# A change to a kernel

A Trainium2 kernel in raw Bass. Each change is traced through the code before it is run; then its result is given, and at the end why.

## The inputs

The reference program's inputs, by name, type and shape:

~~~text
x: float32 [128, 64, 128]
ctx_1024: float32 [128, 64, 128]
cond_1024: float32 [128, 128]
L0_xcond_Wq: float32 [128, 128]
L0_xcond_bq: float32 [128]
L0_xcond_Wkv: float32 [128, 256]
L0_xcond_bkv: float32 [256]
L0_xcond_Wp: float32 [128, 128]
L0_xcond_bp: float32 [128]
L0_xcond_Wss_q: float32 [128, 256]
L0_xcond_bss_q: float32 [256]
L0_xcond_Wss_kv: float32 [128, 256]
L0_xcond_bss_kv: float32 [256]
~~~

## The kernel

This version passes the check below. Parts that the changes do not touch are left out, as marked.

~~~python
import concourse.bass as bass
from concourse import mybir
from contextlib import ExitStack
def cross_attention_kernel(
    nc: bass.Bass,
    x: bass.AP,
    ctx_in: bass.AP,
    cond: bass.AP,
    Wq: bass.AP,
    bq: bass.AP,
    Wkv: bass.AP,
    bkv: bass.AP,
# ... lines 13 to 19 left out
):
# ... lines 21 to 25 left out
    B, L, H = x.shape
    NH = 16
    DH = H // NH
    EPS = 1e-5
    SCALE = float(DH) ** -0.5
    P = 128
    HP = NH // 2
    R = 2 * DH
    NP = 4
    GB = 2 * NP
    COLS = GB * L
    GROUPS = B // GB
    Q_TERMS = [0, 0, 0, 1, 1, 2]
    K_TERMS = [0, 1, 2, 0, 1, 0]
    TERMS = len(Q_TERMS)
    SROWS = TERMS * R
    AROWS = SROWS + 4
    NEWTON = 3
    LINKS = 4 + 3 * NEWTON
    MAGIC = 0x5F3759DF
    RING = 3
    LAG = 3
    VC = 32
    x_g = x.rearrange("(g n b) s h -> g (b s) n h", n=NP, b=2)
    c_g = ctx_in.rearrange("(g n b) s h -> g (b s) n h", n=NP, b=2)
    o_g = out.rearrange("(g n b) s h -> g (b s) n h", n=NP, b=2)
    ctx = ExitStack()
    with ctx:
# ... lines 54 to 59 left out
        wp = sb("wp", [P, H])
        wq_r = sb("wq_r", [P, H])
        wk_r = sb("wk_r", [P, H])
        wss = sb("wss", [P, 2, 2 * H])
        row_bss = sb("row_bss", [1, 2, 2 * H])
        row_bq = sb("row_bq", [1, H])
        row_bkv = sb("row_bkv", [1, 2 * H])
        row_bq_r = sb("row_bq_r", [1, H])
        row_bk_r = sb("row_bk_r", [1, H])
        bp_all = sb("bp_all", [P, H])
        ones_row = sb("ones_row", [1, P])
        ident = sb("ident", [P, P])
        ident_b = sb("ident_b", [P, P], bf16)
        head_ones = sb("head_ones", [2 * 64, GB, 2, L], bf16)
        cnd = sb("cnd", [P, H])
        sig = sb("sig", [P, H])
        sil = sb("sil", [P, H])
        silT = sb("silT", [P, B])
        ada = sb("ada", [P, 4, B])
        fb = sb("fb", [P, 3, B])
        X = sb("X", [P, RING, NP, H])
        C = sb("C", [P, RING, NP, H])
        XB = sb("XB", [P, RING, NP, H])
# ... lines 83 to 88 left out
        XN = sb("XN", [P, 2 * NP, H])
        xT = sb("xT", [P, COLS])
        cT = sb("cT", [P, COLS])
        qk = sb("qk", [P, 2, COLS])
        qk_res = sb("qk_res", [P, 2, COLS])
        parts = sb("parts", [P, 2, 3, COLS], bf16)
        kspread = sb("kspread", [P, 3, GB, 2, L], bf16)
        QS = [sb(f"QS{i}", [P, HP, COLS], bf16) for i in range(RING)]
        KS = [sb(f"KS{i}", [P, HP, GB, 2 * L], bf16) for i in range(RING)]
        VB = [sb(f"VB{i}", [P, GB, HP, VC]) for i in range(RING)]
        nmax = sb("nmax", [P, 2, HP, NP])
        nmax_b = sb("nmax_b", [P, 2, 2 * HP * NP], bf16)
        nmaxT = sb("nmaxT", [P, P], bf16)
        E = sb("E", [P, 2, COLS])
        U = sb("U", [P, 2, COLS])
        rden = sb("rden", [P, 2, NP * 4, 2])
        ON = sb("ON", [P, NP, 2, 4, 2, DH])
        OT = sb("OT", [P, COLS])
        Y = sb("Y", [P, NP, H])
        def bank(name):
# ... lines 109 to 116 stand in the diff
        ident_zero = sem("ident_zero")
        ident_ready = sem("ident_ready")
        ones_ready = sem("ones_ready")
        zeros_ready = sem("zeros_ready")
        kones_in = sem("kones_in")
# ... lines 122 to 124 left out
        silT_done = sem("silT_done")
        silT_ready = sem("silT_ready")
# ... lines 127 to 130 left out
        x_in, c_in, y_out, m_in = sem("x_in"), sem("c_in"), sem("y_out"), sem("m_in")
        q_in = [sem(f"q_in{i}") for i in range(3)]
        k_in = [sem(f"k_in{i}") for i in range(3)]
        bstat_ready, meanvar_ready = [sem("bstat_ready0"), sem("bstat_ready1")], sem("meanvar_ready")
        root = [sem(f"root{i}") for i in range(LINKS)]
        xn_ready, cn_ready, xb_ready = sem("xn_ready"), sem("cn_ready"), sem("xb_ready")
        s_done = [sem(f"s_done{j}") for j in range(HP)]
        max_done = [sem(f"max_done{j}") for j in range(HP)]
        nmax_hi, nmax_lo = sem("nmax_hi"), sem("nmax_lo")
        mT_done, mT_ready = sem("mT_done"), sem("mT_ready")
        xT_done, cT_done = sem("xT_done"), sem("cT_done")
        xT_ready, cT_ready = sem("xT_ready"), sem("cT_ready")
        q_done, k_done, v_done = sem("q_done"), sem("k_done"), sem("v_done")
        q_ready, k_ready, v_ready = sem("q_ready"), sem("k_ready"), sem("v_ready")
        hi_ready = [sem("q_hi"), sem("k_hi")]
        res_ready = [sem("q_res"), sem("k_res")]
        mid_ready = [sem("q_mid"), sem("k_mid")]
        lo_ready = [sem("q_lo"), sem("k_lo")]
        kspread_ready = [sem(f"kspread_ready{i}") for i in range(3)]
        st_done = [sem(f"st_done{j}") for j in range(HP)]
        exp_done = [sem(f"exp_done{j}") for j in range(HP)]
        pv_done = [sem(f"pv_done{j}") for j in range(HP)]
        u_ready = [sem("u_ready0"), sem("u_ready1")]
        ut_done = [sem("ut_done0"), sem("ut_done1")]
        rden_ready = [sem("rden_ready0"), sem("rden_ready1")]
        on_ready = [sem("on_ready0"), sem("on_ready1")]
# ... lines 157 to 171 stand in the diff
            return (t - 1, slot - LAG, 1) if slot >= LAG else (t - 2, slot - LAG + HP, 2)
        def valued(t, slot):
            return attended(t, slot - 1) if slot else (t - 2, HP - LAG - 1, 2)
        def by_batch(ap):
            return ap.rearrange("p (b s) -> p b s", b=GB)
        def per_batch(src, g):
            return src[:, bass.ds(g * GB, GB)].unsqueeze(2).to_broadcast([P, GB, L])
        def used_up(eng, i, part, t):
            if i == 0:
                eng.wait_ge(q_in[part], 16 * Q_TERMS.count(part) * (t + 1))
            else:
                eng.wait_ge(kspread_ready[part], t + 1)
        block = ctx.enter_context(nc.Block())
        @block.sync
        def _(sp):
            sp.dma_start(cnd[:, :], cond).then_inc(cond_in, 16)
            sp.dma_start(wss[:, 0, :], Wss_q).then_inc(w_in, 16)
            sp.dma_start(wss[:, 1, :], Wss_kv).then_inc(w_in, 16)
            sp.dma_start(row_bss[:, 0, :], bss_q.unsqueeze(0)).then_inc(w_in, 16)
            sp.dma_start(row_bss[:, 1, :], bss_kv.unsqueeze(0)).then_inc(w_in, 16)
            sp.dma_start(X[:, 0], x_g[0]).then_inc(x_in, 16)
            sp.dma_start(C[:, 0], c_g[0]).then_inc(c_in, 16)
            sp.dma_start(wq[:, :], Wq).then_inc(w_in, 16)
            sp.dma_start(wkv[:, :], Wkv).then_inc(w_in, 16)
            sp.dma_start(wp[:, :], Wp).then_inc(w_in, 16)
            sp.dma_start(row_bq[:, :], bq.unsqueeze(0)).then_inc(w_in, 16)
            sp.dma_start(row_bkv[:, :], bkv.unsqueeze(0)).then_inc(w_in, 16)
            sp.dma_start(bp_all[:, :], bp.partition_broadcast(P)).then_inc(w_in, 16)
            sp.wait_ge(ones_ready, 2)
            for i in range(RING):
# ... lines 202 to 225 stand in the diff
            sp.wait_ge(y_out, 16 * GROUPS)
            sp.wait_ge(kones_in, 16 * 4 * RING)
        @block.gpsimd
        def _(pool):
            nc.gpsimd.memset(ident[:, :], 0.0).then_inc(ident_zero, 1)
            nc.gpsimd.memset(ident_b[:, :], 0.0).then_inc(ident_zero, 1)
            pool.wait_ge(ident_zero, 2)
            for m in (ident, ident_b):
# ... lines 234 to 246 stand in the diff
                        nc.gpsimd.tensor_tensor(parts[:, i, 2, :], qk_res[:, i, :], parts[:, i, 1, :],
                                                ALU.subtract).then_inc(lo_ready[i], 1)
                    new = (ring + 1) % RING
                    if late:
                        pool.wait_ge(y_ready, t - 1)
                    nc.gpsimd.tensor_tensor(XB[:, new], X[:, new],
                                            bp_all[:, :].unsqueeze(1).to_broadcast([P, NP, H]),
                                            ALU.add).then_inc(xb_ready, 1)
            steps(pool, step)
        @block.scalar
        def _(act):
            act.wait_ge(cond_in, 16)
            nc.scalar.activation(sig[:, :], cnd[:, :], ACT.Exp, scale=-1.0).then_inc(cond_exp, 1)
            def normalise(g, ring, inputs, n0, ready):
                for n in range(NP):
                    ins = nc.scalar.activation(XN[:, n0 + n, :], inputs[:, ring, n, :], ACT.Identity,
                                               bias=shift[:, n0 + n:n0 + n + 1], scale=rstd[:, n0 + n:n0 + n + 1])
                ins.then_inc(ready, 1)
            def exp(g, j, prev):
                act.wait_ge(st_done[j], g + 1)
                if j >= 2:
                    act.wait_ge(pv_done[j - 2], g + 1)
                elif prev:
                    act.wait_ge(pv_done[j + 6], g)
                nc.scalar.activation(E[:, j % 2, :], T_ps[j % 2][:, :], ACT.Exp, scale=SCALE).then_inc(exp_done[j], 1)
            def unnormalised(g, half, prev):
# ... lines 273 to 289 stand in the diff
                        used_up(act, i, 0, t)
                    nc.scalar.activation(parts[:, i, 0, :], qk[:, i, :], ACT.Copy).then_inc(hi_ready[i], 1)
                def middle(i):
                    act.wait_ge(res_ready[i], t + 2)
                    if maxima:
                        used_up(act, i, 1, t)
                    nc.scalar.activation(parts[:, i, 1, :], qk_res[:, i, :], ACT.Copy).then_inc(mid_ready[i], 1)
                def exp_of_slot(slot):
# ... lines 298 to 342 stand in the diff
                            ins = nc.scalar.activation(
                                v_dst[64 * h2:64 * h2 + 64, :, b, :, h2 * DH:(h2 + 1) * DH],
# ... lines 345 to 361 stand in the diff
            nc.vector.memset(ones_row[:, :], 1.0).then_inc(ones_ready, 1)
            nc.vector.memset(head_ones[:, :, :, :].bitcast(fp32), 0.0).then_inc(cond_dve, 1)
            for v in VB:
                nc.vector.memset(v[:, :, :, :], 0.0).then_inc(cond_dve, 1)
            dve.wait_ge(cond_dve, 1 + RING)
            nc.vector.memset(head_ones[0:HP, :, 0, :], 1.0)
            nc.vector.memset(head_ones[64:64 + HP, :, 1, :], 1.0).then_inc(ones_ready, 1)
            for v in VB:
                nc.vector.memset(v[0:64, :, :, R:R + 1], 1.0)
                nc.vector.memset(v[64:128, :, :, R + 1:R + 2], 1.0).then_inc(cond_dve, 1)
            dve.wait_ge(cond_dve, 1 + 2 * RING)
            nc.vector.memset(kspread[:, :, :, :, :].bitcast(fp32), 0.0).then_inc(zeros_ready, 1)
            dve.wait_ge(w_in, 16 * N_W)
            for dst, src in ((wq_r, wq[:, :]), (wk_r, wkv[:, 0:H]), (row_bq_r, row_bq[:, :]),
                             (row_bk_r, row_bkv[:, 0:H])):
                ins = nc.vector.tensor_copy(dst[:, :].rearrange("i (r hp) -> i r hp", r=R),
                                            src.rearrange("i (hp r) -> i r hp", r=R))
# ... lines 379 to 381 left out
            dve.wait_ge(cond_dve, 2 + 2 * RING)
            nc.vector.reciprocal(sig[:, :], sig[:, :]).then_inc(cond_dve, 1)
# ... lines 384 to 396 stand in the diff
            def row_stats(g, ring, inputs, arrived, n0):
                dve.wait_ge(arrived, 16 * (g + 1))
                for n in range(NP):
                    ins = nc.vector.bn_stats(bstat[:, n0 + n, :], inputs[:, ring, n, :])
# ... lines 401 to 407 stand in the diff
                for n in range(2 * NP):
                    ins = nc.vector.bn_aggr(meanvar[:, n, :], bstat[:, n, :])
                ins.then_inc(meanvar_ready, 1)
            def root_link(g, i):
                i32 = mybir.dt.int32
                dve.wait_ge(meanvar_ready if i == 0 else root[i - 1], g + 1)
                if i == 0:
                    ins = nc.vector.tensor_scalar(var_eps[:, :], meanvar[:, :, 1], EPS, None, ALU.add)
                elif i == 1:
                    ins = nc.vector.tensor_scalar(newton[:, 0, :].bitcast(i32), var_eps[:, :].bitcast(i32), 1, None,
                                                  ALU.logical_shift_right)
                elif i == 2:
                    ins = nc.vector.tensor_scalar(rstd[:, :].bitcast(i32), newton[:, 0, :].bitcast(i32),
                                                  -1.0, float(MAGIC), ALU.mult, ALU.add)
                elif i == LINKS - 1:
                    ins = nc.vector.scalar_tensor_tensor(shift[:, :], meanvar[:, :, 0], -1.0, rstd[:, :],
                                                         ALU.mult, ALU.mult)
                elif i % 3 == 0:
                    ins = nc.vector.tensor_tensor(newton[:, 0, :], rstd[:, :], rstd[:, :], ALU.mult)
                elif i % 3 == 1:
                    ins = nc.vector.scalar_tensor_tensor(newton[:, 1, :], newton[:, 0, :], -0.5, var_eps[:, :],
                                                         ALU.mult, ALU.mult)
                else:
# ... lines 431 to 449 stand in the diff
                        dve.wait_ge(hi_ready[i], t + 1)
                        dve.wait_ge(res_ready[i], t + 1)
                    nc.vector.tensor_tensor(by_batch(qk[:, i, :]), by_batch(src[:, :]),
                                            per_batch(fb[:, i, :], t + 1), ALU.add).then_inc(ready, 1)
                def spread(part, ready):
                    dve.wait_ge(ready[1], t + 2)
                    if maxima:
                        dve.wait_ge(k_in[part], 16 * K_TERMS.count(part) * (t + 1))
                    for h2 in range(2):
                        p = slice(64 * h2, 64 * h2 + 64)
                        ins = nc.vector.tensor_copy(kspread[p, part, :, h2, :], by_batch(parts[p, 1, part, :]))
                    ins.then_inc(kspread_ready[part], 1)
                def maximum(j):
                    dve.wait_ge(s_done[j], t + 1)
                    if j == 0 and early:
                        dve.wait_ge(nmax_lo, t)
                    nc.vector.tensor_reduce(nmax[:, :, j, :].rearrange("p h n -> p n h"),
# ... lines 467 to 473 stand in the diff
                    if since(t, 3):
                        dve.wait_ge(ot_done, t - 2)
                    for h in range(2):
                        ins = nc.vector.tensor_tensor(
                            ON[:, :, half, :, h, :],
                            src[:, :, h * DH:(h + 1) * DH].rearrange("p (n j) d -> p n j d", n=NP),
# ... lines 480 to 549 stand in the diff
                        dve.wait_ge(mT_done, t)
                    flat = nmax[:, :, :, :].rearrange("p h j n -> p (h j n)")
                    nc.vector.tensor_copy(nmax_b[:, 0, :], flat).then_inc(nmax_hi, 1)
                    dve.wait_ge(nmax_hi, t + 1)
                    nc.vector.tensor_tensor(nmax_b[:, 1, :], flat, nmax_b[:, 0, :],
                                            ALU.subtract).then_inc(nmax_lo, 1)
                if late:
                    dve.wait_ge(yp_done, t - 1)
# ... lines 558 to 576 stand in the diff
            ins.then_inc(ada_done, 1)
            pe.wait_ge(ada_ready, 1)
# ... lines 579 to 585 stand in the diff
            pe.wait_ge(fb_ready, 1)
            def scores_k(g, ring, j, prev):
                if j >= 2:
                    pe.wait_ge(exp_done[j - 2], g + 1)
                elif prev:
                    pe.wait_ge(exp_done[j + 6], g)
                for b in range(GB):
                    ins = nc.tensor.matmul(T_ps[j % 2][:, b * L:(b + 1) * L], KS[ring][0:AROWS, j, b, :],
                                           QS[ring][0:AROWS, j, b * L:(b + 1) * L], start=True, stop=True)
# ... lines 595 to 608 stand in the diff
                    elif early:
                        pe.wait_ge(max_done[j + 6], t)
                    for b in range(2):
                        for n in range(NP):
                            c = (2 * n + b) * L
                            ins = nc.tensor.matmul(
                                S_ps[j % 2][64 * b:64 * b + 64, n * 2 * L:(n + 1) * 2 * L],
# ... lines 616 to 726 stand in the diff
_OUTS = [((128, 64, 128), 'float32')]
def kernel(**inputs):
# ... lines 729 to 745 left out
~~~

## The check

Each version is built for the chip and then run in the instruction-level simulator with its race detector on. The run must end, and the outputs must be finite and agree with the reference within bounds. A version can fail by a data race, a semaphore race, a deadlock, NaN or inf, wrong values, a read of memory that it has not written, or a refusal by the build. The simulator fills memory that was never written with NaN and refuses most reads of bytes that still belong to an earlier tile. The race detector takes semaphore waits and drains, with what follows from them, as order. Queue order serves between TensorE's matmuls and transposes, except in the row-tile case below; on another engine it does not order a compute instruction's write after an earlier compute instruction's read, whatever the distance. It also counts as data races, when nothing orders them, two engines on one PSUM bank and 32-partition quadrant, reads included; two matmuls from different row tiles of one tiling mode into one bank and quadrant; and two Pool instructions in which different Q7 cores both read or both write the same 16 partitions, the cores being counted from each operand's start partition. A wait on an engine's compute instruction covers its earlier compute instructions. Most reads of SBUF or PSUM bytes last written under another tensor's name are refused, padding included.

## Change 1, to the kernel above

~~~diff
--- before.py
+++ after.py
@@ -109,8 +109,10 @@
             return ctx.enter_context(nc.psum_tensor(name, [P, 512], fp32))
         S_ps = [bank("S0"), bank("S1")]
         T_ps = [bank("T0"), bank("T1")]
-        O_ps = [bank("O0"), bank("O1")]
-        M_ps = [bank("M0"), bank("M1")]
+        O_ps = bank("O")
+        A_ps = bank("bankA")
+        B_ps = bank("bankB")
+        C_ps = bank("bankC")
         w_in = sem("w_in")
         w_ready = sem("w_ready")
         cond_in = sem("cond_in")
@@ -157,15 +159,16 @@
         ot_done, ot_ready, yp_done, y_ready = sem("ot_done"), sem("ot_ready"), sem("yp_done"), sem("y_ready")
         N_W = 10
         def steps(eng, step):
-            first, last = 3, 3 + (GROUPS - 2 - 3) // RING * RING
-            for t in range(-1, first):
-                step(t, t % RING, stats=True, prep=True, maxima=t >= 0, early=t >= 1, late=t >= 2)
-            with eng.Fori(first, last, RING) as t:
+            first, last = 3, 3 + (GROUPS - 3 - 3) // RING * RING
+            for t in range(-2, first):
+                step(t, t % RING, load=True, norm=True, prep=t >= -1, maxima=t >= 0, early=t >= 1, late=t >= 2)
+            with eng.Fori(first, last - RING + 1, RING) as t:
                 for i in range(RING):
-                    step(t + i, (first + i) % RING, stats=True, prep=True, maxima=True, early=True, late=True)
+                    step(t + i, (first + i) % RING, load=True, norm=True, prep=True, maxima=True, early=True,
+                         late=True)
             for t in range(last, GROUPS + 2):
-                step(t, t % RING, stats=t + 2 < GROUPS, prep=t + 1 < GROUPS, maxima=t < GROUPS,
-                     early=t - 1 < GROUPS, late=True)
+                step(t, t % RING, load=t + 3 < GROUPS, norm=t + 2 < GROUPS, prep=t + 1 < GROUPS,
+                     maxima=t < GROUPS, early=t - 1 < GROUPS, late=True)
         def since(t, n):
             return not isinstance(t, int) or t >= n
         def attended(t, slot):
@@ -202,24 +205,33 @@
                 for r in range(4):
                     sp.dma_start(KS[i][SROWS + r:SROWS + r + 1, :, :, :],
                                  head_ones[64 * (r % 2):64 * (r % 2) + HP, :, :, :]).then_inc(kones_in, 16)
-            def step(t, ring, stats, prep, maxima, early, late):
+            def step(t, ring, load, norm, prep, maxima, early, late):
+                stacked, drained = (t + 2, t - 1) if isinstance(t, int) else (sp.snap(t + 2), sp.snap(t - 1))
                 if since(t, 3):
                     sp.wait_ge(y_ready, t - 2)
                     sp.dma_start(o_g[t - 3], Y[:, :, :]).then_inc(y_out, 16)
-                if stats:
-                    if since(t, 1):
-                        sp.wait_ge(xb_ready, t)
-                    sp.dma_start(X[:, (ring + 2) % RING], x_g[t + 2]).then_inc(x_in, 16)
-                    sp.dma_start(C[:, (ring + 2) % RING], c_g[t + 2]).then_inc(c_in, 16)
+                if early:
+                    sp.wait_ge(mT_ready, t)
+                    sp.dma_start(QS[(ring - 1) % RING][SROWS:AROWS, :, :], nmaxT[:, :]).then_inc(m_in, 16)
+                if load:
+                    if since(t, 0):
+                        sp.wait_ge(xb_ready, t + 1)
+                    sp.dma_start(X[:, ring], x_g[t + 3]).then_inc(x_in, 16)
+                    sp.dma_start(C[:, ring], c_g[t + 3]).then_inc(c_in, 16)
                 if prep:
                     if late:
-                        sp.wait_ge(st_done[HP - 1], t - 1)
+                        sp.wait_ge(st_done[HP - 1], drained)
                     for part in range(3):
-                        sp.wait_ge(kspread_ready[part], t + 2)
+                        sp.wait_ge(kspread_ready[part], stacked)
                         for term in range(TERMS):
                             if K_TERMS[term] == part:
                                 sp.dma_start(KS[(ring + 1) % RING][term * R:(term + 1) * R, :, :, :],
                                              kspread[:, part, :, :, :]).then_inc(k_in[part], 16)
+                        sp.wait_ge((hi_ready, mid_ready, lo_ready)[part][0], stacked)
+                        for term in range(TERMS):
+                            if Q_TERMS[term] == part:
+                                sp.dma_start(QS[(ring + 1) % RING][term * R:(term + 1) * R, :, :],
+                                             parts[:, 0, part, :]).then_inc(q_in[part], 16)
             steps(sp, step)
             sp.wait_ge(y_ready, GROUPS)
             sp.dma_start(o_g[GROUPS - 1], Y[:, :, :]).then_inc(y_out, 16)
@@ -234,13 +246,13 @@
                 nc.gpsimd.affine_select(out=m[:, :], in_=m[:, :], compare_op=ALU.not_equal, fill=1.0, base=0,
                                         pattern=[[-1, P]], channel_multiplier=1).then_inc(ident_ready, 1)
             pool.wait_ge(w_in, 16 * N_W)
-            def step(t, ring, stats, prep, maxima, early, late):
-                if prep:
-                    for i in range(2):
+            def step(t, ring, load, norm, prep, maxima, early, late):
+                if prep:
+                    for i in (1, 0):
                         pool.wait_ge(hi_ready[i], t + 2)
                         nc.gpsimd.tensor_tensor(qk_res[:, i, :], qk[:, i, :], parts[:, i, 0, :],
                                                 ALU.subtract).then_inc(res_ready[i], 1)
-                    for i in range(2):
+                    for i in (1, 0):
                         pool.wait_ge(mid_ready[i], t + 2)
                         if maxima:
                             used_up(pool, i, 2, t)
@@ -273,17 +285,9 @@
                 act.wait_ge(pv_done[4 * half + 3], g + 1)
                 if prev:
                     act.wait_ge(ut_done[half], g)
-                nc.scalar.activation(U[:, half, :], O_ps[half][:, :], ACT.Copy).then_inc(u_ready[half], 1)
-            act.wait_ge(root[-1], 1)
-            normalise(0, 0, X, 0, xn_ready)
-            normalise(0, 0, C, NP, cn_ready)
-            def step(t, ring, stats, prep, maxima, early, late):
+                nc.scalar.activation(U[:, half, :], O_ps[:, :], ACT.Copy).then_inc(u_ready[half], 1)
+            def step(t, ring, load, norm, prep, maxima, early, late):
                 new = (ring + 1) % RING
-                def q_stack(part):
-                    for term in range(TERMS):
-                        if Q_TERMS[term] == part:
-                            act.dma_start(QS[new][term * R:(term + 1) * R, :, :],
-                                          parts[:, 0, part, :]).then_inc(q_in[part], 16)
                 def first(i):
                     act.wait_ge((q_ready, k_ready)[i], t + 2)
                     if maxima:
@@ -298,45 +302,40 @@
                     g, j, behind = attended(t, slot)
                     if early if behind == 1 else late:
                         exp(g, j, since(t, behind + 1))
+                exp_of_slot(0)
                 if early:
                     act.wait_ge(mT_done, t)
                     if late:
                         act.wait_ge(m_in, 16 * (t - 1))
-                    nc.scalar.activation(nmaxT[:, :], M_ps[1][:, 0:P // 2].bitcast(bf16),
+                    nc.scalar.activation(nmaxT[:, :], B_ps[:, 0:P // 2].bitcast(bf16),
                                          ACT.Copy).then_inc(mT_ready, 1)
-                    act.wait_ge(mT_ready, t)
-                    act.dma_start(QS[(ring - 1) % RING][SROWS:AROWS, :, :], nmaxT[:, :]).then_inc(m_in, 16)
-                exp_of_slot(0)
-                if late:
-                    unnormalised(t - 2, 0, since(t, 3))
                 exp_of_slot(1)
+                if prep:
+                    first(1)
                 exp_of_slot(2)
                 if prep:
                     first(0)
-                    if late:
-                        act.wait_ge(st_done[HP - 1], t - 1)
-                    act.wait_ge(hi_ready[0], t + 2)
-                    q_stack(0)
                 exp_of_slot(3)
-                if prep:
-                    first(1)
                 if late:
                     unnormalised(t - 2, 1, since(t, 3))
                 if prep:
+                    middle(1)
+                exp_of_slot(4)
+                if norm:
+                    act.wait_ge(root[-1], t + 3)
+                    if prep:
+                        act.wait_ge(cT_done, t + 2)
+                    normalise(t + 2, (ring + 2) % RING, C, NP, cn_ready)
+                if prep:
                     middle(0)
-                exp_of_slot(4)
-                if prep:
-                    act.wait_ge(mid_ready[0], t + 2)
-                    q_stack(1)
                 exp_of_slot(5)
                 if prep:
-                    middle(1)
                     act.wait_ge(v_done, t + 2)
                     if not maxima:
                         act.wait_ge(zeros_ready, 1)
                     if late:
                         act.wait_ge(pv_done[HP - 1], t - 1)
-                    v_src = M_ps[0][:, :].rearrange("p (n hp h2 d) -> p n hp h2 d", n=NP, hp=HP, h2=2)
+                    v_src = A_ps[:, :].rearrange("p (n hp h2 d) -> p n hp h2 d", n=NP, hp=HP, h2=2)
                     v_dst = VB[new][:, :, :, :].rearrange("p (n b) hp c -> p n b hp c", b=2)
                     for b in range(2):
                         for h2 in range(2):
@@ -345,17 +344,13 @@
                                 v_src[64 * b:64 * b + 64, :, :, h2, :], ACT.Copy)
                     ins.then_inc(v_ready, 1)
                 exp_of_slot(6)
-                if stats:
-                    act.wait_ge(root[-1], t + 3)
-                    act.wait_ge(xT_done, t + 2)
+                if norm:
+                    if prep:
+                        act.wait_ge(xT_done, t + 2)
                     normalise(t + 2, (ring + 2) % RING, X, 0, xn_ready)
                 exp_of_slot(7)
-                if prep:
-                    act.wait_ge(lo_ready[0], t + 2)
-                    q_stack(2)
-                if stats:
-                    act.wait_ge(cT_done, t + 2)
-                    normalise(t + 2, (ring + 2) % RING, C, NP, cn_ready)
+                if early:
+                    unnormalised(t - 1, 0, late)
             steps(act, step)
         @block.vector
         def _(dve):
@@ -384,13 +379,13 @@
             dve.wait_ge(cond_dve, 3 + 2 * RING)
             nc.vector.tensor_tensor(sil[:, :], cnd[:, :], sig[:, :], ALU.mult).then_inc(silu_ready, 1)
             dve.wait_ge(silT_done, 1)
-            nc.vector.tensor_copy(silT[:, :], M_ps[0][:, 0:B]).then_inc(silT_ready, 1)
+            nc.vector.tensor_copy(silT[:, :], A_ps[:, 0:B]).then_inc(silT_ready, 1)
             dve.wait_ge(ada_done, 1)
-            a4 = M_ps[1][:, :].rearrange("p (a b) -> p a b", a=4)
+            a4 = B_ps[:, :].rearrange("p (a b) -> p a b", a=4)
             nc.vector.tensor_scalar(ada[:, 0:4:2, :], a4[:, 0:4:2, :], 1.0, None, ALU.add)
             nc.vector.tensor_copy(ada[:, 1:4:2, :], a4[:, 1:4:2, :]).then_inc(ada_ready, 1)
             dve.wait_ge(fb_done, 1)
-            nc.vector.tensor_copy(fb[:, :, :], M_ps[0][:, 0:3 * B].rearrange("p (a b) -> p a b", a=3))\
+            nc.vector.tensor_copy(fb[:, :, :], A_ps[:, 0:3 * B].rearrange("p (a b) -> p a b", a=3))\
                 .then_inc(fb_ready, 1)
             dve.wait_ge(fb_ready, 1)
             dve.wait_ge(ada_ready, 1)
@@ -401,7 +396,7 @@
                 ins.then_inc(bstat_ready[n0 // NP], 1)
             def await_row_stats(g):
                 if since(g, 1):
-                    dve.wait_ge(cn_ready, g)
+                    dve.wait_ge(xn_ready, g)
                 dve.wait_ge(bstat_ready[0], g + 1)
                 dve.wait_ge(bstat_ready[1], g + 1)
             def mean_and_variance():
@@ -431,19 +426,13 @@
                     ins = nc.vector.scalar_tensor_tensor(rstd[:, :], newton[:, 1, :], 1.5, rstd[:, :],
                                                          ALU.add, ALU.mult)
                 ins.then_inc(root[i], 1)
-            row_stats(0, 0, X, x_in, 0)
-            row_stats(0, 0, C, c_in, NP)
-            await_row_stats(0)
-            mean_and_variance()
-            for i in range(LINKS):
-                root_link(0, i)
-            def step(t, ring, stats, prep, maxima, early, late):
+            def step(t, ring, load, norm, prep, maxima, early, late):
                 def scaled(src, dst, i, done, used, ready):
-                    dve.wait_ge(done, t + 2)
-                    if maxima:
-                        dve.wait_ge(used, t + 1)
+                    dve.wait_ge(done, t + 3)
+                    if prep:
+                        dve.wait_ge(used, t + 2)
                     nc.vector.tensor_tensor(by_batch(dst[:, :]), by_batch(src[:, :]),
-                                            per_batch(ada[:, i, :], t + 1), ALU.mult).then_inc(ready, 1)
+                                            per_batch(ada[:, i, :], t + 2), ALU.mult).then_inc(ready, 1)
                 def biased(src, i, done, ready):
                     dve.wait_ge(done, t + 2)
                     if maxima:
@@ -467,7 +456,7 @@
                                             S_ps[j % 2][:, :].rearrange("p (n h k) -> p n h k", n=NP, h=2),
                                             AX.X, ALU.max, negate=True).then_inc(max_done[j], 1)
                 def divide(half):
-                    src = M_ps[half][:, :].rearrange("p (n c) -> p n c", c=VC)
+                    src = (A_ps, B_ps)[half][:, :].rearrange("p (n c) -> p n c", c=VC)
                     dve.wait_ge(ut_done[half], t - 1)
                     nc.vector.reciprocal(rden[:, half], src[:, :, R:R + 2]).then_inc(rden_ready[half], 1)
                     dve.wait_ge(rden_ready[half], t - 1)
@@ -480,70 +469,58 @@
                             rden[:, half, :, h].rearrange("p (n j) -> p n j", n=NP).unsqueeze(3)
                                 .to_broadcast([P, NP, 4, DH]), ALU.mult)
                     ins.then_inc(on_ready[half], 1)
-                if prep:
-                    scaled(M_ps[0], xT, 0, xT_done, q_done, xT_ready)
-                if maxima:
-                    maximum(0)
-                if prep:
-                    scaled(M_ps[1], cT, 2, cT_done, v_done, cT_ready)
-                if maxima:
-                    maximum(1)
-                if stats:
+                def maximum_of_slot(slot):
+                    if maxima:
+                        maximum(slot)
+                def root_links(start, stop):
+                    if norm:
+                        for i in range(start, stop):
+                            root_link(t + 2, i)
+                if prep:
+                    biased(C_ps, 1, k_done, k_ready)
+                if norm:
+                    row_stats(t + 2, (ring + 2) % RING, C, c_in, NP)
+                maximum_of_slot(0)
+                if prep:
+                    biased(A_ps, 0, q_done, q_ready)
+                if norm:
                     row_stats(t + 2, (ring + 2) % RING, X, x_in, 0)
                 if prep:
-                    biased(M_ps[0], 0, q_done, q_ready)
-                if maxima:
-                    maximum(2)
-                if stats:
-                    row_stats(t + 2, (ring + 2) % RING, C, c_in, NP)
-                if prep:
-                    biased(M_ps[1], 1, k_done, k_ready)
-                if stats:
+                    spread(0, hi_ready)
+                if norm:
                     await_row_stats(t + 2)
-                if maxima:
-                    maximum(3)
-                if stats:
+                maximum_of_slot(1)
+                if norm:
                     mean_and_variance()
-                    root_link(t + 2, 0)
+                root_links(0, 1)
+                maximum_of_slot(2)
+                root_links(1, 4)
                 if late:
                     divide(0)
-                if stats:
-                    root_link(t + 2, 1)
-                if prep:
-                    spread(0, hi_ready)
-                if stats:
-                    root_link(t + 2, 2)
-                if maxima:
-                    maximum(4)
-                if stats:
-                    root_link(t + 2, 3)
+                root_links(4, 7)
+                maximum_of_slot(3)
+                root_links(7, 10)
                 if late:
                     divide(1)
-                if stats:
-                    for i in range(4, 7):
-                        root_link(t + 2, i)
-                if maxima:
-                    maximum(5)
-                if stats:
-                    for i in range(7, 10):
-                        root_link(t + 2, i)
+                root_links(10, LINKS)
                 if prep:
                     spread(1, mid_ready)
-                if stats:
-                    for i in range(10, LINKS):
-                        root_link(t + 2, i)
-                if maxima:
-                    maximum(6)
+                maximum_of_slot(4)
+                if norm:
+                    scaled(C_ps, cT, 2, cT_done, v_done, cT_ready)
+                maximum_of_slot(5)
                 if late:
                     dve.wait_ge(ot_done, t - 1)
                     if since(t, 3):
                         dve.wait_ge(yp_done, t - 2)
-                    nc.vector.tensor_tensor(by_batch(OT[:, :]), by_batch(M_ps[1][:, :]),
+                    nc.vector.tensor_tensor(by_batch(OT[:, :]), by_batch(B_ps[:, :]),
                                             per_batch(fb[:, 2, :], t - 2), ALU.add).then_inc(ot_ready, 1)
-                if maxima:
-                    maximum(7)
                 if prep:
                     spread(2, lo_ready)
+                maximum_of_slot(6)
+                if norm:
+                    scaled(C_ps, xT, 0, xT_done, q_done, xT_ready)
+                maximum_of_slot(7)
                 if maxima:
                     dve.wait_ge(max_done[HP - 1], t + 1)
                     if early:
@@ -558,19 +535,19 @@
                     dve.wait_ge(xb_ready, t - 1)
                     if since(t, 3):
                         dve.wait_ge(y_out, 16 * (t - 2))
-                    nc.vector.tensor_tensor(Y[:, :, :], M_ps[0][:, :].rearrange("p (n h) -> p n h", n=NP),
+                    nc.vector.tensor_tensor(Y[:, :, :], A_ps[:, :].rearrange("p (n h) -> p n h", n=NP),
                                             XB[:, (ring - 2) % RING], ALU.add).then_inc(y_ready, 1)
             steps(dve, step)
         @block.tensor
         def _(pe):
             pe.wait_ge(ident_ready, 2)
             pe.wait_ge(silu_ready, 1)
-            nc.tensor.transpose(M_ps[0][:, 0:B], sil[:, :], ident[:, :]).then_inc(silT_done, 1)
+            nc.tensor.transpose(A_ps[:, 0:B], sil[:, :], ident[:, :]).then_inc(silT_done, 1)
             pe.wait_ge(ones_ready, 1)
             pe.wait_ge(w_in, 16 * N_W)
             pe.wait_ge(silT_ready, 1)
             for a in range(4):
-                dst = M_ps[1][:, a * B:(a + 1) * B]
+                dst = B_ps[:, a * B:(a + 1) * B]
                 cols = slice(a % 2 * H, (a % 2 + 1) * H)
                 nc.tensor.matmul(dst, wss[:, a // 2, cols], silT[:, :], start=True, stop=False)
                 ins = nc.tensor.matmul(dst, row_bss[:, a // 2, cols], ones_row[:, :], start=False, stop=True)
@@ -579,7 +556,7 @@
             pe.wait_ge(w_ready, 1)
             for a, (w, row, src) in enumerate(((wq_r[:, :], row_bq_r[:, :], 1), (wk_r[:, :], row_bk_r[:, :], 3),
                                                (wkv[:, H:2 * H], row_bkv[:, H:2 * H], 3))):
-                dst = M_ps[0][:, a * B:(a + 1) * B]
+                dst = A_ps[:, a * B:(a + 1) * B]
                 nc.tensor.matmul(dst, w, ada[:, src, :], start=True, stop=False)
                 ins = nc.tensor.matmul(dst, row, ones_row[:, :], start=False, stop=True)
             ins.then_inc(fb_done, 1)
@@ -595,14 +572,16 @@
                 ins.then_inc(st_done[j], 1)
             def values(g, ring, j, prev):
                 pe.wait_ge(exp_done[j], g + 1)
-                if prev and j % 4 == 0:
-                    pe.wait_ge(u_ready[j // 4], g)
+                if j == 4:
+                    pe.wait_ge(u_ready[0], g + 1)
+                elif prev and j == 0:
+                    pe.wait_ge(u_ready[1], g)
                 r = 32 * (j % 4)
                 for b in range(GB):
-                    ins = nc.tensor.matmul(O_ps[j // 4][r:r + VC, b * L:(b + 1) * L], VB[ring][:, b, j, :],
+                    ins = nc.tensor.matmul(O_ps[r:r + VC, b * L:(b + 1) * L], VB[ring][:, b, j, :],
                                            E[:, j % 2, b * L:(b + 1) * L], start=True, stop=True)
                 ins.then_inc(pv_done[j], 1)
-            def step(t, ring, stats, prep, maxima, early, late):
+            def step(t, ring, load, norm, prep, maxima, early, late):
                 def scores_q(j):
                     if j >= 2:
                         pe.wait_ge(max_done[j - 2], t + 1)
@@ -616,111 +595,117 @@
                                 QS[ring][0:SROWS, j, c:c + L], KS[ring][0:SROWS, j, 2 * n + b, :],
                                 start=True, stop=True)
                     ins.then_inc(s_done[j], 1)
-                def heads_of_slot(slot):
+                def attention_of_slot(slot):
+                    g, j, behind = attended(t, slot)
+                    if early if behind == 1 else late:
+                        scores_k(g, (ring - behind) % RING, j, since(t, behind + 1))
                     g, j, behind = valued(t, slot)
                     if early if behind == 1 else late:
                         values(g, (ring - behind) % RING, j, since(t, behind + 1))
+                def maxima_of_slot(slot):
                     if maxima:
                         scores_q(slot)
-                    g, j, behind = attended(t, slot)
-                    if early if behind == 1 else late:
-                        scores_k(g, (ring - behind) % RING, j, since(t, behind + 1))
-                def transposed(ps, n0, done):
+                def transposed(n0, done):
                     for n in range(NP):
-                        ins = nc.tensor.transpose(ps[:, n * P:(n + 1) * P], XN[:, n0 + n, :], ident[:, :])
+                        ins = nc.tensor.transpose(C_ps[:, n * P:(n + 1) * P], XN[:, n0 + n, :], ident[:, :])
                     ins.then_inc(done, 1)
                 def outputs_back(half):
                     pe.wait_ge(u_ready[half], t - 1)
                     for n in range(NP):
-                        ins = nc.tensor.transpose(M_ps[half][:, n * P:(n + 1) * P],
+                        ins = nc.tensor.transpose((A_ps, B_ps)[half][:, n * P:(n + 1) * P],
                                                   U[:, half, n * P:(n + 1) * P], ident[:, :])
                     ins.then_inc(ut_done[half], 1)
-                if prep:
-                    pe.wait_ge(xn_ready, t + 2)
+                attention_of_slot(0)
+                if early:
+                    pe.wait_ge(nmax_lo, t)
+                    if since(t, 3):
+                        pe.wait_ge(ot_ready, t - 2)
+                    elif late:
+                        pe.wait_ge(mT_ready, t - 1)
+                    nc.tensor.transpose(B_ps[:, 0:P // 2].bitcast(bf16),
+                                        nmax_b[:, :, :].rearrange("p a c -> p (a c)"),
+                                        ident_b[:, :]).then_inc(mT_done, 1)
+                if prep:
+                    pe.wait_ge(cT_ready, t + 2)
+                    pe.wait_ge(xT_ready, t + 2)
+                    nc.tensor.matmul(C_ps[:, :], wk_r[:, :], cT[:, :], start=True, stop=True).then_inc(k_done, 1)
+                if maxima:
+                    for part in range(3):
+                        pe.wait_ge(k_in[part], 16 * K_TERMS.count(part) * (t + 1))
+                        pe.wait_ge(q_in[part], 16 * Q_TERMS.count(part) * (t + 1))
+                maxima_of_slot(0)
+                attention_of_slot(1)
+                if prep:
+                    pe.wait_ge(xT_ready, t + 2)
                     if since(t, 3):
                         pe.wait_ge(y_ready, t - 2)
                     elif maxima:
                         pe.wait_ge(v_ready, t + 1)
-                    transposed(M_ps[0], 0, xT_done)
-                if maxima:
-                    for part in range(3):
-                        pe.wait_ge(q_in[part], 16 * Q_TERMS.count(part) * (t + 1))
-                        pe.wait_ge(k_in[part], 16 * K_TERMS.count(part) * (t + 1))
-                heads_of_slot(0)
+                    nc.tensor.matmul(A_ps[:, :], wq_r[:, :], xT[:, :], start=True, stop=True).then_inc(q_done, 1)
+                maxima_of_slot(1)
+                attention_of_slot(2)
+                maxima_of_slot(2)
                 if early:
-                    pe.wait_ge(nmax_lo, t)
-                    if since(t, 3):
-                        pe.wait_ge(ot_ready, t - 2)
-                    else:
-                        pe.wait_ge(k_ready, t + 1)
-                    nc.tensor.transpose(M_ps[1][:, 0:P // 2].bitcast(bf16),
-                                        nmax_b[:, :, :].rearrange("p a c -> p (a c)"),
-                                        ident_b[:, :]).then_inc(mT_done, 1)
-                if prep:
-                    pe.wait_ge(cn_ready, t + 2)
-                    if early:
-                        pe.wait_ge(mT_ready, t)
-                    elif maxima:
-                        pe.wait_ge(k_ready, t + 1)
-                    transposed(M_ps[1], NP, cT_done)
-                heads_of_slot(1)
-                if prep:
-                    pe.wait_ge(xT_ready, t + 2)
-                    nc.tensor.matmul(M_ps[0][:, :], wq_r[:, :], xT[:, :], start=True, stop=True).then_inc(q_done, 1)
-                heads_of_slot(2)
-                if prep:
-                    pe.wait_ge(cT_ready, t + 2)
-                    nc.tensor.matmul(M_ps[1][:, :], wk_r[:, :], cT[:, :], start=True, stop=True).then_inc(k_done, 1)
+                    pe.wait_ge(m_in, 16 * t)
+                    if not late:
+                        pe.wait_ge(kones_in, 16 * 4 * RING)
+                attention_of_slot(3)
                 if late:
                     if prep:
                         pe.wait_ge(q_ready, t + 2)
                     else:
                         pe.wait_ge(y_ready, t - 2)
                     outputs_back(0)
+                maxima_of_slot(3)
                 if early:
-                    pe.wait_ge(m_in, 16 * t)
-                    if not late:
-                        pe.wait_ge(kones_in, 16 * 4 * RING)
-                heads_of_slot(3)
-                if late:
-                    if prep:
-                        pe.wait_ge(k_ready, t + 2)
-                    elif early:
+                    pe.wait_ge(v_ready, t)
+                attention_of_slot(4)
+                if late:
+                    if early:
                         pe.wait_ge(mT_ready, t)
                     else:
                         pe.wait_ge(ot_ready, t - 2)
                     outputs_back(1)
-                if early:
-                    pe.wait_ge(v_ready, t)
-                heads_of_slot(4)
+                maxima_of_slot(4)
+                attention_of_slot(5)
                 if prep:
                     if late:
                         pe.wait_ge(on_ready[0], t - 1)
                     else:
                         pe.wait_ge(q_ready, t + 2)
-                    pe.wait_ge(cT_ready, t + 2)
                     for n in range(NP):
-                        ins = nc.tensor.matmul(M_ps[0][:, n * H:(n + 1) * H], cT[:, n * P:(n + 1) * P],
+                        ins = nc.tensor.matmul(A_ps[:, n * H:(n + 1) * H], cT[:, n * P:(n + 1) * P],
                                                wkv[:, H:2 * H], start=True, stop=True)
                     ins.then_inc(v_done, 1)
-                heads_of_slot(5)
+                if norm:
+                    pe.wait_ge(cn_ready, t + 3)
+                    if prep:
+                        pe.wait_ge(k_ready, t + 2)
+                    transposed(NP, cT_done)
+                maxima_of_slot(5)
+                attention_of_slot(6)
                 if late:
                     pe.wait_ge(on_ready[0], t - 1)
                     pe.wait_ge(on_ready[1], t - 1)
                     for n in range(NP):
-                        ins = nc.tensor.transpose(M_ps[1][:, n * P:(n + 1) * P],
+                        ins = nc.tensor.transpose(B_ps[:, n * P:(n + 1) * P],
                                                   ON[:, n].rearrange("p a j h d -> p (a j h d)"), ident[:, :])
                     ins.then_inc(ot_done, 1)
-                heads_of_slot(6)
+                maxima_of_slot(6)
+                attention_of_slot(7)
+                if norm:
+                    pe.wait_ge(xn_ready, t + 3)
+                    pe.wait_ge(cT_ready, t + 3)
+                    transposed(0, xT_done)
                 if late:
                     pe.wait_ge(ot_ready, t - 1)
                     if prep:
                         pe.wait_ge(v_ready, t + 2)
                     for n in range(NP):
-                        ins = nc.tensor.matmul(M_ps[0][:, n * H:(n + 1) * H], OT[:, n * P:(n + 1) * P],
+                        ins = nc.tensor.matmul(A_ps[:, n * H:(n + 1) * H], OT[:, n * P:(n + 1) * P],
                                                wp[:, :], start=True, stop=True)
                     ins.then_inc(yp_done, 1)
-                heads_of_slot(7)
+                maxima_of_slot(7)
             steps(pe, step)
 _INS = ['x', 'ctx_1024', 'cond_1024', 'L0_xcond_Wq', 'L0_xcond_bq', 'L0_xcond_Wkv', 'L0_xcond_bkv', 'L0_xcond_Wp',
         'L0_xcond_bp', 'L0_xcond_Wss_q', 'L0_xcond_bss_q', 'L0_xcond_Wss_kv', 'L0_xcond_bss_kv']
~~~

### Trace

1. The diff, hunk by hunk.
- PSUM: `O_ps`, `M_ps` pairs become O, bankA, bankB, bankC.
- `steps`: starts at -2, flags `load`/`norm`, Fori stop `last - RING + 1`.
- SP: takes over the m_in and Q-stack DMAs, loads group t+3, uses `snap`.
- Pool: visits i as (1, 0).
- ACT: reads `O_ps`, `B_ps`, `A_ps`; prologue and `q_stack` removed; C normalised before X; `unnormalised(t - 1, 0)` ends the step.
- DVE: setup reads renamed; `await_row_stats` waits xn_ready; `scaled` works on group t+2; step reordered.
- PE: one O bank, transposes for group t+2 in bankC, step reordered.

2. Space and loop. S, T (2 each), O, A, B, C are 8 banks of 2 KiB, exactly the eight the Trainium skill's PSUM page gives. `a4` splits 512 columns by four, so B=128 and GROUPS=16. Then last = 3 + 10//3*3 = 12. Fori(3, 10, 3) runs 3, 6, 9, covering t=3..11, and the tail runs 12..17. Largest loop load: t=11 reads `x_g[14]`; the tail's t=12 reads 15, and t=13 has load false. All groups are loaded once: 0 before, 1 at t=-2, 2 at t=-1.

3. X ring. Does `X[:, ring]` at step t overwrite live data? It held group t. `sp.wait_ge(xb_ready, t + 1)` needs Pool's XB of group t, made in step t-1 after hi_ready of both i for group t. hi_ready follows q_ready/k_ready, thus q_done, xT_ready, xn_ready and cn_ready. Statistics, both normalisations and XB are all behind it. At t=0 the wait is 1, group 0.
Several x_in loads share one semaphore; the Trainium skill's DMA page warns that a wait of 16(g+1) could be filled by a later DMA. The old code already had groups 0 and 1 outstanding from SP with `wait_ge(arrived, 16 * (g + 1))`; the new code adds group 2 to the same queue and same style. This remains a residual risk, not a newly formed kind of wait.

4. bankC, t=-2: cn_ready 1, transposes, cT_done 1, `scaled` waits t+3=1, cT_ready 1; PE waits `cT_ready, t + 3`, writes X transposes, xT_ready 1. At t=-1 the k matmul waits cT_ready 1 and xT_ready 1; `biased(C_ps, ...)` gives k_ready 1; the next transposes wait `k_ready, t + 2` = 1. Every writer waits for the previous DVE reader. cT itself is rewritten after v_done t+2, xT after q_done t+2; k precedes v on PE.

5. bankA, middle step: q waits y_ready t-2 (Y of step t-1); outputs_back(0) waits q_ready; v waits on_ready[0] t-1; yp waits v_ready t+2; Y waits yp_done. At t=2 no Y exists, and v_ready 3 comes from step 1. At t=15 outputs_back(0) waits y_ready 13, which step 14 made. Each handoff has its wait.

6. bankB: mT waits ot_ready t-2 for t≥3, mT_ready 1 at t=2, and at t=1 only ada_ready, the earlier reader. outputs_back(1) waits mT_ready t; the OT transposes wait on_ready[1]; the OT read waits ot_done. At t=17 outputs_back(1) uses ot_ready 15, made in step 16.

7. Single bank O. Slots 0..3 of step t run values 4..7 of group t-2, slots 4..7 run 0..3 of t-1. j=4 waits u_ready[0] g+1, given by `unnormalised(t - 1, 0, late)` at the end of the previous ACT step. j=0 waits u_ready[1] g = t-1, given by `unnormalised(t - 2, 1, ...)` after exp slot 3, which needs pv_done[7] from PE slot 3. First trip: t=1 writes j 0..3 of group 0 with prev false; ACT ends with u_ready[0]=1; t=2 slot 0 waits 1. ACT reads the whole bank only between these two waits, and all four quadrants were written. U[:,0] is reused after ut_done[0] t-1, from outputs_back(0) earlier in step t.

8. Deadlock in a middle step. PE slot 0 needs u_ready[0] t-1 (old step), mT needs nmax_lo t (old), k needs xT_ready (old). SP passes y_ready t-2 (old), then mT_ready t, so m_in 16t arrives before PE slot 3. ACT: exp 0, nmaxT, exp 1, first(1), exp 2, first(0), exp 3 (st_done[0], PE slot 3), then u_ready[1], which frees PE slot 4. DVE reaches root's end after divide(1), needing ut_done[1] from PE after slot 4; that needs nothing later from ACT. ACT's C normalise needs root; PE's slot 5 transposes need cn_ready, with v_done issued before them. spread(1) needs mid_ready[1], given before exp 4. X normalise follows exp 6, needing st_done[3] at PE slot 6. PE slot 7 then needs exp_done[3], given by exp 6. Pool's `y_ready, t - 1` is satisfied by DVE's end, which needs only old XB. No cycle appears.

9. Removed and moved waits. The Q stack moved to SP: QS slot (t+1)%3 held group t-2, and SP waits st_done[7] ≥ t-1 before both stacks. QS[SROWS:] is written after mT_ready t; ACT rewrites nmaxT after m_in 16(t-1). ACT's old `mT_ready` and `lo_ready[0]` waits went with their DMAs.
`await_row_stats` on xn_ready: ACT now does C then X, so xn_ready covers both reads of shift and rstd.

10. Pool order (1, 0). DVE waits only lo_ready[1], which no longer covers lo of i=0. Can Pool overwrite `qk_res[:, 0]`, or ACT `parts[:, 0, 1]`, without order after that read? Both follow q_ready t+2, from q_done, which PE issues after `q_in[part]` for part 2; SP issued that DMA after lo_ready[0]. PE's k matmul precedes those waits, but i=1 is covered by DVE's spread(2), which waits lo_ready[1] before the next `biased`. Ordered.

11. Other same-engine reuse: nmax waits nmax_lo t; qk waits hi and res; ON waits ot_done t-2; rden follows on_ready, PE, ut_done; bstat and meanvar are closed by meanvar_ready and root. XN's halves wait cT_done and xT_done t+2. Operand legality: bankB is read by ACT and DVE only, Pool touches no PSUM. `sp.snap(t + 2)` takes a loop expression, the form that turns a register into a value.

12. Weighing: nothing found fails. The riskiest access is the shared O bank, closed by `pe.wait_ge(u_ready[0], g + 1)` together with `pe.wait_ge(u_ready[1], g)`. Residual doubt lies in shared x_in waits and left-out lines. The forecast is a pass.

Verdict before the run: it passes the check (chance of passing: 80 in 100).

### Result

The version failed with a semaphore race.

~~~text
SemaphoreRace: DVE (I-1270) waits for semaphore $118 c_in >= 32, which can be met by SP (I-79) (incremented it to 32) and also by SP (I-81) (incremented it to 48): on hardware the wait may pass after either.
~~~

## Trying a fix

The message says that DVE's wait `c_in >= 32`, the one for group 1 at t=-1, may be met by load I-79 (to 32) or I-81 (to 48). SP issues group 1 at t=-2 and group 2 at t=-1; `since(t, 0)` is false in both, so nothing separates them. Step 3 of the trace named this doubt but let it go. The line `c_g[t + 3]` sets it off, and later steps share it: DVE awaits 16*(t+3) in step t, while SP's `xb_ready, t + 1` reaches back only to step t-1. The increment to 16*(t+4) must follow that wait or the increments it counts. The second keeps the earlier load: SP awaits loads up to t+2 first. `x_in` has the same slip.

~~~diff
--- before.py
+++ after.py
@@ -217,4 +217,6 @@
                     if since(t, 0):
                         sp.wait_ge(xb_ready, t + 1)
+                    sp.wait_ge(x_in, 16 * (t + 3))
+                    sp.wait_ge(c_in, 16 * (t + 3))
                     sp.dma_start(X[:, ring], x_g[t + 3]).then_inc(x_in, 16)
                     sp.dma_start(C[:, ring], c_g[t + 3]).then_inc(c_in, 16)
~~~

Before step t, groups 0 to t+2 have been issued, so each semaphore reaches exactly 16*(t+3): 16 at t=-2, 240 at t=12. The new waits need only loads already on the queue, so they close no cycle, and each later increment follows the counted ones. No space is added. The risks are SP's registers for the two loop expressions and a later fault that this early stop hid; `m_in`, `q_in`, `k_in` and `y_out` appear ordered through their existing waits. Chance of passing: 78 in 100.

The patched version passed the check.

The run confirms that the reported race is gone and no second fault shows; the patched version was not run on a chip. The fault is cured, since each load now follows the landing of the one before. The price is overlap: two groups' loads are no longer in flight together, and SP's K and Q stacks of the same step queue behind both waits. The `x_in` wait was not tested alone.

## Why change 1 failed

An increment that a wait for at least a count did not count is safe when it comes after the wait, or after the increments that the wait counted; the next load had neither. The Trainium skill's DMA page gives the ground: 16 is the sum of separate engine completions, so a later DMA's early ones can fill an earlier DMA's count.

Before the change, SP had passed `kspread_ready` of the previous step, and DVE's `spread(0)` follows both `row_stats` there.

A chip is harmed: the page reports stale partitions on trn2 from this pattern, so `bn_stats` may read rows of C not yet landed.

The trace in hindsight. Step 3 came to the place and dismissed it: "This remains a residual risk, not a newly formed kind of wait". It cited the warning, then let the earlier kernel's habit close the question.

What it did not check is which loads were separated before. The old load of `x_g[t + 2]` at t = 0 came after step -1's `kspread_ready` waits, and so after the statistics of group 1 had been awaited. Moving the load one group further while the statistics stayed at `t + 2` removed that order. Laying SP's t = -2 and t = -1 beside DVE's wait for group 1 shows it.

Groups 0 and 1 were unseparated by any printed SP wait on their statistics in the old kernel too; why no report names that pair is not shown. The patched version orders that pair as well. Step 12 repeated the fault by leaving the matter as doubt.

To carry over. When a change prefetches one group further through DMAs that share a counting semaphore, check for each load that its issue is ordered after the consumer's wait on the previous load, or after that load's completion, in the first trips as well as the middle ones.
